# A change to a kernel

A Trainium2 kernel in raw Bass. Each change is traced through the code before it is run; then its result is given, and at the end why.

## The inputs

The reference program's inputs, by name, type and shape:

~~~text
dense_ctx: float32 [512, 16]
ids: int32 [512, 64]
tbl_0: float32 [1000, 16]
tbl_1: float32 [1250, 16]
tbl_2: float32 [125000, 16]
tbl_3: float32 [1000, 16]
tbl_4: float32 [12500, 16]
tbl_5: float32 [125000, 16]
tbl_6: float32 [1250, 16]
tbl_7: float32 [125000, 16]
tbl_8: float32 [125000, 16]
tbl_9: float32 [125000, 16]
tbl_10: float32 [12500, 16]
tbl_11: float32 [1000, 16]
tbl_12: float32 [125000, 16]
tbl_13: float32 [125000, 16]
tbl_14: float32 [125000, 16]
tbl_15: float32 [1000, 16]
tbl_16: float32 [12500, 16]
tbl_17: float32 [125000, 16]
tbl_18: float32 [1250, 16]
tbl_19: float32 [1250, 16]
tbl_20: float32 [1250, 16]
tbl_21: float32 [125000, 16]
tbl_22: float32 [1000, 16]
tbl_23: float32 [125000, 16]
tbl_24: float32 [125000, 16]
tbl_25: float32 [1250, 16]
tbl_26: float32 [125000, 16]
tbl_27: float32 [1250, 16]
tbl_28: float32 [1250, 16]
tbl_29: float32 [12500, 16]
tbl_30: float32 [12500, 16]
tbl_31: float32 [12500, 16]
tbl_32: float32 [12500, 16]
tbl_33: float32 [125000, 16]
tbl_34: float32 [12500, 16]
tbl_35: float32 [12500, 16]
tbl_36: float32 [1000, 16]
tbl_37: float32 [1250, 16]
tbl_38: float32 [1000, 16]
tbl_39: float32 [12500, 16]
tbl_40: float32 [1000, 16]
tbl_41: float32 [1250, 16]
tbl_42: float32 [1250, 16]
tbl_43: float32 [1000, 16]
tbl_44: float32 [1250, 16]
tbl_45: float32 [1250, 16]
tbl_46: float32 [12500, 16]
tbl_47: float32 [12500, 16]
tbl_48: float32 [1250, 16]
tbl_49: float32 [1000, 16]
tbl_50: float32 [1000, 16]
tbl_51: float32 [12500, 16]
tbl_52: float32 [12500, 16]
tbl_53: float32 [1000, 16]
tbl_54: float32 [1000, 16]
tbl_55: float32 [1000, 16]
tbl_56: float32 [1000, 16]
tbl_57: float32 [1250, 16]
tbl_58: float32 [1000, 16]
tbl_59: float32 [1000, 16]
tbl_60: float32 [1250, 16]
tbl_61: float32 [1250, 16]
tbl_62: float32 [1250, 16]
tbl_63: float32 [1250, 16]
W_top1: float32 [400, 512]
b_top1: float32 [512]
W_top2: float32 [512, 256]
b_top2: float32 [256]
W_top3: float32 [256, 1]
L0_rec_W0: float32 [128, 4096]
L0_rec_b0: float32 [128]
L0_rec_W1: float32 [128, 8192]
L0_rec_b1: float32 [128]
L0_rec_W2: float32 [128, 8192]
L0_rec_b2: float32 [128]
~~~

## The kernel

This version passes the check below. Parts that the changes do not touch are left out, as marked.

~~~python
from contextlib import ExitStack
import numpy as np
import concourse.bass as bass
from concourse import mybir
F32 = mybir.dt.float32
F32R = mybir.dt.float32r
I32 = mybir.dt.int32
ALU = mybir.AluOpType
ACT = mybir.ActivationFunctionType
AX = mybir.AxisListType
P = 128
BATCH, FIELDS, EMBED, HID, DENSE = 512, 64, 16, 128, 16
COLS = 512
CHUNK_B = COLS // EMBED
CHUNKS = BATCH // CHUNK_B
HALF_B = CHUNK_B // 2
SHIFTS = 8
PAIR_SHIFTS = 4
QUAD = 4
GROUP_B = P // EMBED
BLOCKS = CHUNK_B // GROUP_B
X0_ROWS = 3 * FIELDS
X1_ROWS = HID + SHIFTS
L2_GROUPS = SHIFTS * SHIFTS // QUAD // QUAD
GROUPS = 1 + L2_GROUPS
ALL_GROUPS = CHUNKS * GROUPS
SPLIT_UNITS = 3
L1_SPLIT = SPLIT_UNITS * QUAD
L2_SPLIT = L2_GROUPS * SPLIT_UNITS * QUAD
SPLIT_TILES = L1_SPLIT + L2_SPLIT
L1_PLAIN, L2_PLAIN = QUAD, L2_GROUPS * QUAD
Z_SLOT = {0: 0, 1: 1, 3: 2}
SPLIT_SLOT = {1: 0, 3: 1, 2: 2}
L1_PAIR = {1: 0, 0: 1, 2: 2, 3: 3}
COPIES = PAIR_SHIFTS + SHIFTS
LAND_SLOTS = 3
LANDED = 2 * 16
W2_PART = 16
F_BLOCK = 8
HALF_BLOCKS = FIELDS // F_BLOCK
GRAM_BLOCKS = 2 * HALF_BLOCKS
PLAIN_BLOCKS = W2_PART // F_BLOCK
TOP1, TOP2 = 512, 256
def is_plain(k):
    return k % HALF_BLOCKS < PLAIN_BLOCKS
def splits_before(k):
    return sum(not is_plain(n) for n in range(k))
class Chunk:
    def __init__(self, n, r):
        self.n, self.r = n, r
        self.par = r % 2
    def plus(self, k):
        return Chunk(self.n, self.r + k)
    def is_(self, number):
        return isinstance(self.n, int) and 2 * self.n + self.r == number
    def count(self, per_chunk, more=0):
        if isinstance(self.n, int):
            return per_chunk * (2 * self.n + self.r) + more
        return self.n * (2 * per_chunk) + (per_chunk * self.r + more)
    def turn(self, per_turn, more=0):
        if isinstance(self.n, int):
            return per_turn * (self.n + self.r // 2) + more
        return self.n * per_turn + (per_turn * (self.r // 2) + more)
class Group:
    def __init__(self, chunk, j, k=None):
        self.chunk, self.j, self.k = chunk, j, k
        self.is_first = chunk.is_(0) and j == -1
    def count(self, per_group, more=0):
        return self.chunk.count(GROUPS * per_group, per_group * (1 + self.j) + more)
    def copies(self, more=0):
        return self.chunk.count(COPIES, PAIR_SHIFTS + self.k + more)
    def land_slot(self, n):
        return (PAIR_SHIFTS + self.k + n) % LAND_SLOTS
    def landed(self, n):
        return self.chunk.count(LANDED * COPIES // LAND_SLOTS, LANDED * ((PAIR_SHIFTS + self.k + n) // LAND_SLOTS + 1))
def layer1_group(c):
    if c.is_(0):
        return Group(c, -1, -PAIR_SHIFTS)
    if c.is_(1):
        return Group(c.plus(-1), 0, 0)
    return Group(c.plus(-1), 2, 4)
def layer2_group(c, i):
    if c.is_(0):
        return Group(c, i + 1, PAIR_SHIFTS + 2 * i)
    if i < 2 or c.is_(CHUNKS - 1):
        return Group(c, i, 2 * i)
    return Group(c, i + 1, PAIR_SHIFTS + 2 * i)
def build(nc, ids, field_info, tables, dense, w0a, w0b, w0a_split, w0b_split, w1, w1_split, w2, bias, wt1, wt1d, bt1, wt2, bt2, wt3, ident, mask, out):
    x0_scratch = nc.dram_tensor("x0_scratch", (CHUNKS, X0_ROWS, COLS), F32, kind="Internal").ap()
    x1_scratch = nc.dram_tensor("x1_scratch", (CHUNKS, X1_ROWS, COLS), F32, kind="Internal").ap()
    gram_scratch = nc.dram_tensor("gram_scratch", (HID, 2 * CHUNKS, FIELDS, HALF_B), F32, kind="Internal").ap()
    with ExitStack() as ctx:
        def sb(name, shape, dt=F32):
            return ctx.enter_context(nc.sbuf_tensor(name, shape, dt))
        def ps(name, shape):
            return ctx.enter_context(nc.psum_tensor(name, shape, F32))
        def sem(name):
            return ctx.enter_context(nc.semaphore(name))
        def sb_twice(name, other, shape):
            with nc.sbuf_tensor(other, shape, F32) as whole:
                pass
            return ctx.enter_context(nc.sbuf_tensor(name, shape, F32R)), whole
# ... lines 103 to 107 left out
        w0_sb = sb("w0_sb", [P, L1_PLAIN + 1, HID])
# ... lines 109 to 139 left out
        def gram_view(b):
            return b.rearrange("p q (h n) -> p (q h) n", h=CHUNKS // QUAD).rearrange("p c (f b) -> p c f b", f=F_BLOCK)
        gram_buffers = [gram_view(b) for b in (z[:, 0], z[:, 1], z[:, 2], x0_shift[:, 1, 0:QUAD], x0_shift[:, 1, QUAD:])]
        GRAM_BUFFERS = len(gram_buffers)
        gram_hi, gram_lo = ([gram_view(b[:, slot]) for slot in range(len(SPLIT_SLOT))] for b in (z_hi, z_lo))
        GRAM_SLOTS = len(gram_hi)
        wt2_sb = land[:, 0:2, :].rearrange("p a (h n) -> p (a h) n", h=2)
        h1, h2, y_sb = z[:, 2], z_lo_whole[:, 2], z_sq[0:1, :]
        acc1 = ps("acc1", [P, COLS])
# ... lines 149 to 169 left out
        formed = sem("formed")
        halves_formed = sem("halves_formed")
        rounded = sem("rounded")
        halves_rounded = sem("halves_rounded")
        subtracted = sem("subtracted")
        halves_split = sem("halves_split")
        used = sem("used")
# ... lines 177 to 187 left out
        def _(sp):
            def at(*offsets):
                return [x if isinstance(x, int) else sp.compute_val(x) for x in offsets]
            def wait_all(*waits):
                for s, value in [(s, at(value)[0]) for s, value in waits]:
                    sp.wait_ge(s, value)
                sp.sem_inc(sp_passed, 1)
            sp.dma_start(ids_sb, ids).then_inc(ids_in, 16)
            sp.dma_start(info_sb[:, :], field_info).then_inc(ids_in, 16)
            sp.dma_start(w_whole[:, 0:L1_SPLIT, :], w0a_split).then_inc(w0_in, 16)
            sp.dma_start(w0b_split_stage, w0b_split).then_inc(w0_in, 16)
            sp.dma_start(w0_sb[:, :, :], w0a).then_inc(w0_in, 16)
            sp.dma_start(w0b_stage, w0b).then_inc(w0_in, 16)
            sp.dma_start(w_whole[:, L1_SPLIT:, :], w1_split).then_inc(w1_split_in, 16)
            for t, s in ((bias_sb, bias), (ident_sb, ident), (mask_sb, mask)):
                sp.dma_start(t[:, :], s).then_inc(const_in, 16)
            sp.dma_start(w1_sb[:, :, :], w1).then_inc(w1_in, 16)
            def store_x0(c):
                offsets = at(*(c.count(X0_ROWS * COLS, s * (COLS // 2)) for s in range(2)))
                wait_all((gathered[c.par], c.turn(16 * HALF_B, 16 * HALF_B)))
                for s in range(2):
                    src = emb[s * FIELDS:(s + 1) * FIELDS, c.par, :].rearrange("p (r n) -> p r n", r=1)
                    dst = bass.AP(x0_scratch.tensor, offsets[s],
                                  [[COLS, FIELDS], [FIELDS * COLS, 3], [1, COLS // 2]])
                    sp.dma_start(dst, src.to_broadcast([FIELDS, 3, COLS // 2])).then_inc(x0_stored[c.par], 16)
            def load_copies(c, first, end, loaded, *waits):
                offset, = at(c.count(X0_ROWS * COLS, first * SHIFTS * COLS))
                wait_all(*waits)
                sp.dma_start(x0_shift[:, c.par, first:end], bass.AP(
                    x0_scratch.tensor, offset,
                    [[COLS, P], [SHIFTS * COLS, end - first], [1, COLS]])).then_inc(loaded[c.par], 16)
            def load_x0(c):
                waits = [(x0_stored[c.par], c.turn(32, 32))]
                if not (c.is_(0) or c.is_(1)):
                    waits.append((halves_formed, Group(c.plus(-2), 4).count(2, 2)))
                load_copies(c, 1, 5, x0_loaded, *waits)
            def load_x0_rest(c):
                load_copies(c, 5, SHIFTS, x0_rest_loaded)
            def load_x0_base(c):
                if c.is_(0) or c.is_(1):
                    load_copies(c, 0, 1, x0_rest_loaded)
                else:
                    load_copies(c, 0, 1, x0_rest_loaded,
                                (x0_turned, c.count(1, -1)))
# ... lines 232 to 244 left out
            def store_x1(c):
                offsets = at(c.count(X1_ROWS * COLS), c.count(X1_ROWS * COLS, HID * COLS))
                wait_all((x1_ready, c.count(1, 1)))
                for offset, n in zip(offsets, (HID, SHIFTS)):
                    sp.dma_start(bass.AP(x1_scratch.tensor, offset, [[COLS, n], [1, COLS]]),
                                 x1[0:n, :]).then_inc(x1_stored, 16)
            def load_shift(c, i):
                g, n = layer2_group(c, i // 2), i % 2
                offset, = at(c.count(X1_ROWS * COLS, i * COLS))
                waits = [(copied, g.copies(n - LAND_SLOTS + 1))]
                if i == 0:
                    waits.append((x1_stored, c.count(32, 32)))
                wait_all(*waits)
                sp.dma_start(land[:, g.land_slot(n), :], bass.AP(
                    x1_scratch.tensor, offset, [[COLS, P], [1, COLS]])).then_inc(landed[g.land_slot(n)], LANDED)
            def store_gram(c, half):
                offset, = at(c.count(2 * FIELDS * HALF_B, half * FIELDS * HALF_B))
                wait_all((gram_staged, c.count(BLOCKS, 2 * half + 2)))
                sp.dma_start(bass.AP(gram_scratch.tensor, offset,
                                     [[2 * CHUNKS * FIELDS * HALF_B, HID], [1, FIELDS * HALF_B]]),
                             gram[:, :, :].rearrange("p f b -> p (f b)")).then_inc(gram_stored, 16)
            def round_(c, near_end=False):
                prev, nxt = c.plus(-1), c.plus(1)
                load_x0(nxt)
                load_x0_rest(nxt)
                load_pair(nxt, 0)
                load_pair(nxt, 1)
                load_x0_base(nxt)
                if not c.is_(1):
                    store_gram(c.plus(-2), 1)
                load_pair(nxt, 2)
                load_pair(nxt, 3)
                for i in range(4, SHIFTS):
                    load_shift(c, i)
                store_gram(prev, 0)
                store_x1(nxt)
                for i in range(LAND_SLOTS):
                    load_shift(nxt, i)
                load_shift(nxt, 3)
                if not near_end:
                    store_x0(c.plus(2))
# ... lines 286 to 311 left out
            store_x0(c0.plus(2))
            round_(c1)
            with sp.Fori(0, (CHUNKS - 4) // 2) as n:
                round_(Chunk(n, 2))
                round_(Chunk(n, 3))
            end = Chunk(0, CHUNKS - 1)
            round_(end.plus(-1), near_end=True)
            for par in range(2):
                sp.wait_ge(x0_stored[par], 16 * CHUNKS)
            sp.dma_start(dense_sb, dense).then_inc(top_in, 16)
            sp.wait_ge(halves_formed, Group(end.plus(-1), 4).count(2, 2))
            sp.wait_ge(x0_turned, CHUNKS - 1)
            sp.dma_start(wt1_sb, wt1).then_inc(top_in, 16)
            sp.dma_start(wt1d_sb, wt1d).then_inc(top_in, 16)
            sp.dma_start(w2_parts[0], w2[:, 0:W2_PART, :]).then_inc(w2_in[0], 16)
            def load_gram(k):
                half, fb = k // HALF_BLOCKS, k % HALF_BLOCKS
                sp.dma_start(gram_buffers[k % GRAM_BUFFERS].rearrange("p c f b -> p c (f b)"), bass.AP(
                    gram_scratch.tensor, (half * CHUNKS * FIELDS + fb * F_BLOCK) * HALF_B,
                    [[2 * CHUNKS * FIELDS * HALF_B, HID], [FIELDS * HALF_B, CHUNKS], [1, F_BLOCK * HALF_B]],
                )).then_inc(gram_loaded[k % GRAM_BUFFERS], 16)
            def reload_gram(k):
                old = k - GRAM_BUFFERS
                if is_plain(old):
                    sp.wait_ge(gram_used, old + 1)
                else:
                    sp.wait_ge(gram_split, splits_before(old) + 1)
                load_gram(k)
            def load_w2(part, groups_used):
                sp.wait_ge(used, Group(end, groups_used).count(4))
                sp.dma_start(w2_parts[part], w2[:, part * W2_PART:(part + 1) * W2_PART, :]).then_inc(w2_in[part], 16)
            for i in range(4, SHIFTS - 1):
                load_shift(end, i)
            store_gram(end.plus(-2), 1)
            load_shift(end, SHIFTS - 1)
            load_w2(1, 1)
            load_w2(2, 2)
            store_gram(end.plus(-1), 0)
            load_w2(3, 3)
            sp.wait_ge(copied, CHUNKS * COPIES)
            sp.dma_start(wt2_sb, wt2).then_inc(wt2_in, 16)
            sp.wait_ge(gram_stored, 2 * 16 * (CHUNKS - 2))
            sp.wait_ge(used, QUAD * ALL_GROUPS)
            load_gram(0)
            store_gram(end.plus(-1), 1)
            load_gram(1)
            load_gram(2)
            store_gram(end, 0)
# ... lines 360 to 374 left out
        def _(pool):
            def begin_gathers(c):
                pool.wait_ge(rows_copied, c.count(1, 1))
                pool.sem_inc(gather_begun, 1)
            def gather(c, js):
                for j in js:
                    pool.indirect_dma_start(
                        out=emb[:, c.par, j * EMBED:(j + 1) * EMBED], out_offset=None, in_=tables,
                        in_offset=bass.IndirectOffsetOnAxis(ap=rows_chunk[:, c.par, j:j + 1], axis=0),
                    ).then_inc(gathered[c.par], 16)
            def low_part(g, pos):
                slot = SPLIT_SLOT[pos]
                pool.wait_ge(rounded, g.count(2, (pos + 1) // 2))
                pool.tensor_tensor(z_lo[:, slot], z[:, Z_SLOT[pos]], z_hi[:, slot].bitcast(F32),
                                   ALU.subtract).then_inc(subtracted, 1)
            def round_(c, look_up=True, groups=GROUPS):
                done = 0
                for j in range(groups):
                    for pos in (1, 3):
                        low_part(Group(c, j), pos)
                        if look_up and done == 0:
                            begin_gathers(c.plus(2))
                        if look_up:
                            upto = -(-HALF_B * (2 * j + pos // 2 + 1) // (2 * groups))
                            gather(c.plus(2), range(done, upto))
                            done = upto
            for c in (Chunk(0, 0), Chunk(0, 1)):
                begin_gathers(c)
                gather(c, range(HALF_B))
            low_part(layer1_group(Chunk(0, 0)), 3)
            with pool.Fori(0, (CHUNKS - 2) // 2) as n:
                round_(Chunk(n, 0))
                round_(Chunk(n, 1))
            round_(Chunk(0, CHUNKS - 2), look_up=False)
            round_(Chunk(0, CHUNKS - 1), look_up=False, groups=L2_GROUPS)
        @block.vector
        def _(dve):
            dve.wait_ge(ids_in, 32)
            for part, cols in enumerate((slice(0, 2 * HALF_B), slice(2 * HALF_B, CHUNKS * HALF_B))):
                step = 3 * part
                dve.tensor_scalar(ids_tmp[:, cols], ids_sb[:, cols], 0.0, info_sb[:, 0:1], ALU.is_lt, ALU.mult).then_inc(rows_step, 1)
                dve.wait_ge(rows_step, step + 1)
# ... lines 417 to 421 left out
            dve.wait_ge(w0_in, 64)
            w0_flat = w0_sb[:, :, :].rearrange("p t o -> p (t o)")
            dve.tensor_tensor(w_whole[:, 0:L1_SPLIT, :], w_whole[:, 0:L1_SPLIT, :], w0b_split_stage, ALU.add).then_inc(w0_summed, 1)
            dve.tensor_tensor(w0_flat, w0_flat, w0b_stage, ALU.add).then_inc(w0_summed, 1)
            def split_weights(step, tiles):
                dve.wait_ge(w_rounded, step)
                dve.tensor_tensor(w_lo[:, tiles, :], w_whole[:, tiles, :], w_hi[:, tiles, :].bitcast(F32),
                                  ALU.subtract).then_inc(w_split, 1)
            split_weights(1, slice(0, L1_SPLIT))
            split_weights(2, slice(L1_SPLIT, SPLIT_TILES))
            dve.wait_ge(const_in, 48)
            dve.tensor_scalar(bias3_sb[:, :], bias_sb[:, 2:3], float(EMBED), None, ALU.mult).then_inc(bias3_ready, 1)
            dve.wait_ge(w0_summed, 2)
            def times(bank, tiles, x0_tiles):
                return operand[bank][:, :].rearrange("p (q n) -> p q n", q=1).to_broadcast([P, tiles, COLS]), x0_tiles
            def form(g, pos, bank, x0_tiles):
                if not g.is_first:
                    if pos == 0:
                        dve.wait_ge(used, g.count(4, -3))
                    else:
                        dve.wait_ge(subtracted, g.count(2, -2 + (pos + 1) // 2))
                dve.tensor_tensor(z[:, Z_SLOT[pos]], *times(bank, QUAD, x0_tiles), ALU.mult).then_inc(formed, 1)
            def form_half(g, half, bank, x0_tiles):
                if not g.is_first or half:
                    dve.wait_ge(halves_split, g.count(2, half))
                dve.tensor_tensor(z_ps[:, :, :], *times(bank, 2, x0_tiles), ALU.mult).then_inc(halves_formed, 1)
            def split_half(g, half):
                dve.wait_ge(halves_rounded, g.count(2, half + 1))
                tiles = slice(2 * half, 2 * half + 2)
                dve.tensor_tensor(z_lo[:, SPLIT_SLOT[2], tiles], z_ps[:, :, :],
                                  z_hi[:, SPLIT_SLOT[2], tiles].bitcast(F32), ALU.subtract).then_inc(halves_split, 1)
            def layer1(c, pos, half=None):
                g, pair = layer1_group(c), L1_PAIR[pos]
                if half != 1:
                    dve.wait_ge(copied, g.copies(pair + 1))
                if pair == 0:
                    dve.wait_ge(x0_loaded[c.par], c.turn(16, 16))
                if half is None:
                    form(g, pos, pair % 2, x0_shift[:, c.par, 1:5])
                else:
                    form_half(g, half, pair % 2, x0_shift[:, c.par, 1 + 2 * half:3 + 2 * half])
            def layer2(c, i, pos, half=None):
                g = layer2_group(c, i)
                if pos in (1, 2) and half != 1:
                    dve.wait_ge(copied, g.copies(pos // 2 + 1))
                if i == 0 and pos == 1:
                    dve.wait_ge(x0_rest_loaded[c.par], c.turn(32, 32))
                tile = QUAD * (pos % 2)
                if half is None:
                    form(g, pos, pos // 2, x0_shift[:, c.par, tile:tile + QUAD])
                else:
                    form_half(g, half, pos // 2, x0_shift[:, c.par, tile + 2 * half:tile + 2 * half + 2])
            def form_block(c, b):
                if b == 0:
                    dve.wait_ge(x0_turned, c.count(1, 1))
                if not (c.is_(0) and b < 2):
                    dve.wait_ge(gram_done, c.count(BLOCKS, b - 1))
                dve.tensor_tensor(
                    blocks[:, b % 2], x0t_ps[:, b:b + 1, :].to_broadcast([P, GROUP_B, FIELDS]),
                    mask_sb[:, :].rearrange("p (b f) -> p b f", f=1).to_broadcast([P, GROUP_B, FIELDS]),
                    ALU.mult).then_inc(block_ready, 1)
            def sum1(c):
                dve.wait_ge(x1_ready, c.count(1, 1))
                dve.tensor_reduce(sums[:, 0, bass.ds(c.count(CHUNK_B), CHUNK_B)],
                                  x1[:, :].rearrange("p (b d) -> p b d", d=EMBED), AX.X, ALU.add).then_inc(sum1_ready, 1)
            def sum2(c):
                dve.wait_ge(x2_ready, c.count(1, 1))
                dve.tensor_reduce(sums[:, 1, bass.ds(c.count(CHUNK_B), CHUNK_B)],
                                  x2[:, :].rearrange("p (b d) -> p b d", d=EMBED), AX.X, ALU.add).then_inc(sum2_ready, 1)
            def layer2_middle(c, i):
                layer2(c, i, 2, half=0)
                layer2(c, i, 3)
                split_half(layer2_group(c, i), 0)
                layer2(c, i, 2, half=1)
            def layer1_middle(c):
                layer1(c, 2, half=0)
                layer1(c, 3)
                split_half(layer1_group(c), 0)
                layer1(c, 2, half=1)
            def round_(c):
                prev, nxt = c.plus(-1), c.plus(1)
                layer2_middle(c, 0)
                layer2(c, 1, 1)
                split_half(layer2_group(c, 0), 1)
                sum1(c)
                layer2(c, 1, 0)
                layer2_middle(c, 1)
                form_block(prev, 0)
                layer1(nxt, 1)
                split_half(layer2_group(c, 1), 1)
                sum2(prev)
                layer1(nxt, 0)
                form_block(prev, 1)
                layer1_middle(nxt)
                form_block(prev, 2)
                layer2(c, 2, 1)
                split_half(layer1_group(nxt), 1)
                layer2(c, 2, 0)
                layer2_middle(c, 2)
                layer2(c, 3, 1)
                split_half(layer2_group(c, 2), 1)
                layer2(c, 3, 0)
                layer2_middle(c, 3)
                form_block(prev, 3)
                layer2(nxt, 0, 1)
                split_half(layer2_group(c, 3), 1)
                layer2(nxt, 0, 0)
# ... lines 529 to 531 left out
            layer1(c0, 0)
            dve.wait_ge(rounded, 1)
            dve.tensor_tensor(z_lo[:, SPLIT_SLOT[1]], z[:, Z_SLOT[1]], z_hi[:, SPLIT_SLOT[1]].bitcast(F32),
                              ALU.subtract).then_inc(subtracted, 1)
            layer1_middle(c0)
            split_half(g0, 1)
# ... lines 538 to 579 left out
            sum2(end)
            def split_w2(part):
                tiles = slice((part - 1) * W2_PART, part * W2_PART)
                dve.wait_ge(w2_rounded, part)
                dve.tensor_tensor(w_lo[:, tiles, :], w_whole[:, tiles, :], w_hi[:, tiles, :].bitcast(F32),
                                  ALU.subtract).then_inc(w2_split, 1)
# ... lines 586 to 590 left out
            for k in range(GRAM_BLOCKS):
                if not is_plain(k):
                    n = splits_before(k)
                    dve.wait_ge(gram_rounded, n + 1)
# ... lines 595 to 597 left out
        def _(act):
            def to_bank(g, n, bank, released=None):
                slot = g.land_slot(n)
                act.wait_ge(landed[slot], g.landed(n))
                if released is not None:
                    act.wait_ge(*released)
                act.activation(operand[bank][:, :], land[:, slot, :], ACT.Copy).then_inc(copied, 1)
            def released_by_layer2(g, bank):
                return (formed, g.count(3, 2)) if bank == 0 else (halves_formed, g.count(2, 2))
            def released_by_layer1(g, bank):
                return (halves_formed, g.count(2, 2)) if bank == 0 else (formed, g.count(3, 3))
            def take_rows(c):
                if c.is_(0) or c.is_(2):
                    act.wait_ge(rows_ready, 1 if c.is_(0) else 2)
                if not (c.is_(0) or c.is_(1)):
                    act.wait_ge(x0_stored[c.par], c.turn(32))
                    act.sem_inc(rows_free, 1)
                act.activation(rows_chunk[:, c.par, :], rows[:, bass.ds(c.count(HALF_B), HALF_B)], ACT.Copy).then_inc(rows_copied, 1)
            def round_unit(g, pos):
                act.wait_ge(formed, g.count(3, pos))
                if not g.is_first:
                    act.wait_ge(used, g.count(4, pos - 3))
                act.activation(z_hi[:, SPLIT_SLOT[pos]], z[:, Z_SLOT[pos]], ACT.Copy).then_inc(rounded, 1)
            def round_half(g, half):
                act.wait_ge(halves_formed, g.count(2, half + 1))
                if not g.is_first:
                    if half == 0:
                        act.wait_ge(half_used, g.count(1))
                    else:
                        act.wait_ge(used, g.count(4, -1))
                act.activation(z_hi[:, SPLIT_SLOT[2], 2 * half:2 * half + 2], z_ps[:, :, :], ACT.Copy).then_inc(halves_rounded, 1)
            def square(c):
                if not c.is_(0):
                    act.wait_ge(used, layer1_group(c.plus(-1)).count(4, 1))
                act.activation(z_sq[:, :], land[0:FIELDS, layer1_group(c).land_slot(0), :], ACT.Square).then_inc(squared, 1)
            def take_x1(c):
                act.wait_ge(used, layer1_group(c).count(4, 4))
                if not c.is_(0):
                    act.wait_ge(x1_stored, c.count(32))
                    act.wait_ge(sum1_ready, c.count(1))
                act.activation(x1[:, :], acc1[:, :], ACT.Identity, bias=bias_sb[:, 0:1]).then_inc(x1_ready, 1)
            def take_x2(c):
                act.wait_ge(used, layer2_group(c, 3).count(4, 4))
                if not c.is_(0):
                    act.wait_ge(sum2_ready, c.count(1))
                    act.wait_ge(x2_turned, c.count(1))
                act.activation(x2[:, :], acc2[:, :], ACT.Identity, bias=bias_sb[:, 1:2]).then_inc(x2_ready, 1)
            def take_x2t(c):
                act.wait_ge(x2_turned, c.count(1, 1))
                if not c.is_(0):
                    act.wait_ge(gram_done, c.count(BLOCKS))
                act.activation(x2t[:, :], turn_gram_ps[:, :], ACT.Copy).then_inc(x2t_ready, 1)
            def take_gram(c, b):
                act.wait_ge(gram_done, c.count(BLOCKS, b + 1))
                if b % 2 == 0 and not (c.is_(0) and b == 0):
                    act.wait_ge(gram_stored, c.count(32, 16 * (b // 2)))
                act.activation(gram[:, :, b % 2 * GROUP_B:(b % 2 + 1) * GROUP_B].rearrange("p f b -> p b f"),
                               turn_gram_ps[:, :].rearrange("p (b f) -> p b f", f=FIELDS), ACT.Copy).then_inc(gram_staged, 1)
            def round_(c, look_up=True):
                prev, nxt = c.plus(-1), c.plus(1)
                a, b, m, d, e, f = (layer2_group(c, 0), layer2_group(c, 1), layer1_group(nxt),
                                    layer2_group(c, 2), layer2_group(c, 3), layer2_group(nxt, 0))
                to_bank(b, 0, 0, released_by_layer2(a, 0))
                if look_up:
                    take_rows(c.plus(2))
                round_half(a, 0)
                take_x2(prev)
                round_unit(a, 3)
                if not c.is_(1):
                    take_gram(c.plus(-2), 3)
                round_half(a, 1)
                to_bank(b, 1, 1, released_by_layer2(a, 1))
                round_unit(b, 1)
                to_bank(m, 0, 0, released_by_layer2(b, 0))
                round_half(b, 0)
                take_x2t(prev)
                round_unit(b, 3)
                square(nxt)
                round_half(b, 1)
                to_bank(m, 1, 1, released_by_layer2(b, 1))
                to_bank(m, 2, 0, (formed, m.count(3, 1)))
                round_unit(m, 1)
                to_bank(m, 3, 1, (formed, m.count(3, 2)))
                round_half(m, 0)
                take_gram(prev, 0)
                round_unit(m, 3)
                to_bank(d, 0, 0, released_by_layer1(m, 0))
                round_half(m, 1)
                to_bank(d, 1, 1, released_by_layer1(m, 1))
                round_unit(d, 1)
                to_bank(e, 0, 0, released_by_layer2(d, 0))
                round_half(d, 0)
                round_unit(d, 3)
                take_x1(nxt)
                take_gram(prev, 1)
                round_half(d, 1)
                to_bank(e, 1, 1, released_by_layer2(d, 1))
                round_unit(e, 1)
                round_half(e, 0)
                to_bank(f, 0, 0, released_by_layer2(e, 0))
                round_unit(e, 3)
                take_gram(prev, 2)
                round_half(e, 1)
                to_bank(f, 1, 1, released_by_layer2(e, 1))
                round_unit(f, 1)
            c0, c1 = Chunk(0, 0), Chunk(0, 1)
            g0, g1 = layer1_group(c0), layer1_group(c1)
            take_rows(c0)
            take_rows(c1)
            act.wait_ge(w0_summed, 1)
            act.activation(w_hi[:, 0:L1_SPLIT, :], w_whole[:, 0:L1_SPLIT, :], ACT.Copy).then_inc(w_rounded, 1)
            act.wait_ge(w1_split_in, 16)
            act.activation(w_hi[:, L1_SPLIT:, :], w_whole[:, L1_SPLIT:, :], ACT.Copy).then_inc(w_rounded, 1)
            to_bank(g0, 0, 0)
            to_bank(g0, 1, 1)
            square(c0)
            to_bank(g0, 2, 0, (formed, 1))
            round_unit(g0, 1)
            to_bank(g0, 3, 1, (formed, 2))
            round_half(g0, 0)
            round_unit(g0, 3)
            round_half(g0, 1)
            take_rows(c0.plus(2))
            to_bank(g1, 0, 0, released_by_layer1(g0, 0))
            to_bank(g1, 1, 1, released_by_layer1(g0, 1))
            square(c1)
            act.wait_ge(const_in, 48)
            to_bank(g1, 2, 0, (formed, g1.count(3, 1)))
            round_unit(g1, 1)
            take_x1(c0)
            to_bank(g1, 3, 1, (formed, g1.count(3, 2)))
            round_half(g1, 0)
            round_unit(g1, 3)
            round_half(g1, 1)
            first = layer2_group(c0, 0)
            to_bank(first, 0, 0, released_by_layer1(g1, 0))
            to_bank(first, 1, 1, released_by_layer1(g1, 1))
            round_unit(first, 1)
            for i in range(L2_GROUPS):
                g = layer2_group(c0, i)
                after = layer2_group(c0, i + 1) if i < L2_GROUPS - 1 else layer2_group(c1, 0)
                to_bank(after, 0, 0, released_by_layer2(g, 0))
                round_half(g, 0)
                round_unit(g, 3)
                if i == 0:
                    take_x1(c1)
                round_half(g, 1)
                to_bank(after, 1, 1, released_by_layer2(g, 1))
                round_unit(after, 1)
            round_(c1)
            with act.Fori(0, (CHUNKS - 4) // 2) as n:
                round_(Chunk(n, 2))
                round_(Chunk(n, 3))
            end = Chunk(0, CHUNKS - 1)
            prev = end.plus(-1)
            round_(prev, look_up=False)
            for i in range(L2_GROUPS):
                g = layer2_group(end, i)
                after = layer2_group(end, i + 1) if i < L2_GROUPS - 1 else None
                if after:
                    to_bank(after, 0, 0, released_by_layer2(g, 0))
# ... lines 759 to 776 left out
            take_gram(prev, 3)
            def round_w2(part):
                tiles = slice((part - 1) * W2_PART, part * W2_PART)
                act.wait_ge(w2_in[part], 16)
                act.activation(w_hi[:, tiles, :], w_whole[:, tiles, :], ACT.Copy).then_inc(w2_rounded, 1)
            def round_gram(k):
                if is_plain(k):
                    return
                n = splits_before(k)
                act.wait_ge(gram_loaded[k % GRAM_BUFFERS], 16 * (k // GRAM_BUFFERS + 1))
                if n >= GRAM_SLOTS:
                    act.wait_ge(gram_used, 1 + [j for j in range(k) if not is_plain(j)][n - GRAM_SLOTS])
                act.activation(gram_hi[n % GRAM_SLOTS], gram_buffers[k % GRAM_BUFFERS], ACT.Copy).then_inc(gram_rounded, 1)
            round_w2(1)
# ... lines 791 to 804 left out
            act.wait_ge(top_in, 6 * 16)
            for m, bank in enumerate((acc1[:, :], operand[0][:, :], operand[1][:, :], z_ps[:, 0, :])):
                act.wait_ge(top1_done, m + 1)
                act.activation(h1[:, m, :], bank, ACT.Relu, bias=bt1_sb[:, m:m + 1]).then_inc(h1_ready, 1)
            for m, bank in enumerate((turn_gram_ps[:, :], x0t_ps[:, :, :].rearrange("p b f -> p (b f)"))):
                act.wait_ge(top2_done, m + 1)
                act.activation(h2[:, m, :], bank, ACT.Relu, bias=bt2_sb[:, m:m + 1]).then_inc(h2_ready, 1)
            act.wait_ge(top3_done, 1)
            act.activation(y_sb, acc2[0:1, :], ACT.Copy).then_inc(y_ready, 1)
        @block.tensor
        def _(pe):
            def float_unit(g, acc, weights, tile0, start=False):
                pe.wait_ge(formed, g.count(3, 2))
                for q in range(QUAD):
                    mm = pe.matmul(acc[:, :], weights[:, tile0 + q, :], z[:, Z_SLOT[0], q, :], start=start and q == 0, stop=False)
                mm.then_inc(used, 1)
            def split_tile(acc, tile, slot, q, stop):
                for n, (w, zz) in enumerate(((w_hi, z_hi), (w_hi, z_lo), (w_lo, z_hi))):
                    mm = pe.matmul(acc[:, :], w[:, tile, :], zz[:, slot, q, :], start=False, stop=stop and n == 2)
                return mm
            def split_unit(g, pos, acc, tile0, stop=False):
                pe.wait_ge(subtracted, g.count(2, (pos + 1) // 2))
                for q in range(QUAD):
                    mm = split_tile(acc, tile0 + q, SPLIT_SLOT[pos], q, stop and q == QUAD - 1)
                mm.then_inc(used, 1)
            def halves_unit(g, acc, tile0):
                for half, done in enumerate((half_used, used)):
                    pe.wait_ge(halves_split, g.count(2, half + 1))
                    for q in (2 * half, 2 * half + 1):
                        mm = split_tile(acc, tile0 + q, SPLIT_SLOT[2], q, False)
                    mm.then_inc(done, 1)
            def layer1(c):
                g = layer1_group(c)
                pe.wait_ge(squared, c.count(1, 1))
                if not c.is_(0):
                    pe.wait_ge(x1_ready, c.count(1))
                pe.matmul(acc1[:, :], w0_sb[0:FIELDS, L1_PLAIN, :], z_sq[:, :], start=True, stop=False)
                float_unit(g, acc1, w0_sb, 0)
                split_unit(g, 1, acc1, 0)
                halves_unit(g, acc1, QUAD)
                split_unit(g, 3, acc1, 2 * QUAD, stop=True)
            def layer2(c, i, positions):
                g = layer2_group(c, i)
                for pos in positions:
                    tile0 = L1_SPLIT + (SPLIT_UNITS * i + pos - 1) * QUAD
                    if pos == 0:
                        if i == 0 and not c.is_(0):
                            pe.wait_ge(x2_ready, c.count(1))
                        float_unit(g, acc2, w1_sb, QUAD * i, start=i == 0)
                    elif pos == 2:
                        halves_unit(g, acc2, tile0)
                    else:
                        if i == L2_GROUPS - 1 and pos == 3 and not c.is_(0):
                            pe.wait_ge(block_ready, c.count(BLOCKS))
                        split_unit(g, pos, acc2, tile0, stop=i == L2_GROUPS - 1 and pos == 3)
            def turn_x0(c):
                for b in range(BLOCKS):
                    t = pe.transpose(x0t_ps[:, b, :], x0_shift[0:FIELDS, c.par, 0, b * P:(b + 1) * P],
                                     ident_sb[0:FIELDS, 0:FIELDS])
                t.then_inc(x0_turned, 1)
            def turn_x2(c):
                if not c.is_(0):
                    pe.wait_ge(gram_staged, c.count(BLOCKS))
                pe.wait_ge(x2_ready, c.count(1, 1))
                for b in range(BLOCKS):
                    t = pe.transpose(turn_gram_ps[:, b * P:(b + 1) * P], x2[:, b * P:(b + 1) * P], ident_sb[:, :])
                t.then_inc(x2_turned, 1)
            def gram_of(c, b):
                if b == 0:
                    pe.wait_ge(x2t_ready, c.count(1, 1))
                else:
                    pe.wait_ge(gram_staged, c.count(BLOCKS, b))
                pe.wait_ge(block_ready, c.count(BLOCKS, b + 1))
                pe.matmul(turn_gram_ps[:, :], x2t[:, b * P:(b + 1) * P],
                          blocks[:, b % 2].rearrange("p b f -> p (b f)"), start=True, stop=True).then_inc(gram_done, 1)
            def round_(c, last=False):
                prev = c.plus(-1)
                layer2(c, 0, (0, 1))
                turn_x2(prev)
                layer2(c, 0, (2, 3))
                layer2(c, 1, (0,))
                gram_of(prev, 0)
                layer2(c, 1, (1, 2, 3))
                if not last:
                    layer1(c.plus(1))
                layer2(c, 2, (0,))
                gram_of(prev, 1)
                layer2(c, 2, (1, 2, 3))
                layer2(c, 3, (0,))
                gram_of(prev, 2)
                layer2(c, 3, (1, 2, 3))
                turn_x0(c)
                gram_of(prev, 3)
# ... lines 898 to 916 left out
            def top1_begin(m):
                pe.matmul(top_banks[m], wt1d_sb[:, m * P:(m + 1) * P], dense_sb, start=True, stop=False)
                pe.matmul(top_banks[m], wt1_sb[:, 0, m * P:(m + 1) * P], sums[:, 0, :], start=False, stop=False)
# ... lines 920 to 923 left out
            def layer3(k):
# ... lines 925 to 933 left out
                else:
# ... lines 935 to 938 left out
                    for f in range(F_BLOCK):
                        tile = (fb - PLAIN_BLOCKS) * F_BLOCK + f
                        for m, (w, g) in enumerate(((w_hi, gram_hi), (w_hi, gram_lo), (w_lo, gram_hi))):
                            mm = pe.matmul(acc, w[:, tile, :], g[slot][:, :, f, :], start=False,
                                           stop=last and f == F_BLOCK - 1 and m == 2)
                mm.then_inc(gram_used, 1)
            top1_begin(0)
            turn_x2(end)
# ... lines 947 to 961 left out
            for m in range(TOP1 // P):
                pe.matmul(top_banks[m], wt1_sb[:, 2, m * P:(m + 1) * P], sums[:, 2, :],
                          start=False, stop=True).then_inc(top1_done, 1)
            pe.wait_ge(wt2_in, 16)
            for m, bank in enumerate((turn_gram_ps[:, :], x0t_ps[:, :, :].rearrange("p b f -> p (b f)"))):
                for k in range(TOP1 // P):
                    if m == 0:
                        pe.wait_ge(h1_ready, k + 1)
                    mm = pe.matmul(bank, wt2_sb[:, k, m * P:(m + 1) * P], h1[:, k, :],
                                   start=k == 0, stop=k == TOP1 // P - 1)
                mm.then_inc(top2_done, 1)
            for k in range(TOP2 // P):
                pe.wait_ge(h2_ready, k + 1)
                mm = pe.matmul(acc2[0:1, :], wt3_sb[:, k:k + 1], h2[:, k, :], start=k == 0, stop=k == TOP2 // P - 1)
            mm.then_inc(top3_done, 1)
def shift_rows():
    p, i, k = np.meshgrid(np.arange(P), np.arange(SHIFTS), np.arange(SHIFTS), indexing="ij")
    return ((p + i) % HID) * FIELDS + (p + SHIFTS * k) % FIELDS
def pair_fields():
    p, m, k = np.meshgrid(np.arange(P), np.arange(PAIR_SHIFTS), np.arange(1, 5), indexing="ij")
    f = (p + m + PAIR_SHIFTS * (p >= FIELDS)) % FIELDS
    g = (p + SHIFTS * k) % FIELDS
    return f.reshape(P, 16), g.reshape(P, 16)
def kernel(**inputs):
    import concourse.bacc as bacc
    from concourse.bass_utils import run_bass_kernel_spmd as run
    a = {k: np.asarray(v) for k, v in inputs.items()}
    table_list = [a[f"tbl_{f}"] for f in range(FIELDS)]
    sizes = np.array([t.shape[0] for t in table_list])
    first_row = np.concatenate([[0], np.cumsum(sizes)[:-1]])
    info = np.tile(np.stack([sizes, sizes - 1, first_row], axis=1), (2, 1)).astype(np.float32)
    ids = a["ids"].reshape(CHUNKS, 2, HALF_B, FIELDS).transpose(1, 3, 0, 2).reshape(P, CHUNKS * HALF_B)
    w0 = a["L0_rec_W0"]
    f, g = pair_fields()
    once = (f - g) % FIELDS == FIELDS // 2
    pairs = w0[:, f * FIELDS + g].transpose(1, 2, 0).reshape(P, 1, QUAD, QUAD * HID)
    pairs_turned = w0[:, g * FIELDS + f].transpose(1, 2, 0)
    pairs_turned[once] = 0
    pairs_turned = pairs_turned.reshape(P, 1, QUAD, QUAD * HID)
    squares = np.zeros((P, HID), np.float32)
    squares[0:FIELDS] = w0[:, np.arange(FIELDS) * (FIELDS + 1)].T
    w1 = a["L0_rec_W1"][:, shift_rows().reshape(P, -1)].transpose(1, 2, 0).reshape(P, L2_GROUPS, QUAD, QUAD * HID)
    w2 = a["L0_rec_W2"].reshape(HID, HID, FIELDS).transpose(1, 2, 0)
    arrays = {
        "ids": ids, "field_info": info, "tables": np.concatenate(table_list, axis=0), "dense": a["dense_ctx"].T,
        "w0a": np.concatenate([pairs[:, :, 1].reshape(P, -1), squares], axis=1).reshape(P, L1_PLAIN + 1, HID),
        "w0b": np.concatenate([pairs_turned[:, :, 1].reshape(P, -1), np.zeros_like(squares)], axis=1),
        "w0a_split": pairs[:, :, [0, 2, 3]].reshape(P, L1_SPLIT, HID), "w0b_split": pairs_turned[:, :, [0, 2, 3]].reshape(P, L1_SPLIT, HID),
        "w1": w1[:, :, 0].reshape(P, L2_PLAIN, HID), "w1_split": w1[:, :, 1:].reshape(P, L2_SPLIT, HID), "w2": w2,
        "bias": np.stack([a["L0_rec_b0"], a["L0_rec_b1"], a["L0_rec_b2"]], axis=1),
        "wt1": a["W_top1"][0:3 * HID].reshape(3, P, TOP1).transpose(1, 0, 2), "wt1d": a["W_top1"][3 * HID:],
        "bt1": a["b_top1"].reshape(TOP1 // P, P).T, "wt2": a["W_top2"].reshape(TOP1 // P, P, TOP2).transpose(1, 0, 2),
        "bt2": a["b_top2"].reshape(TOP2 // P, P).T, "wt3": a["W_top3"].reshape(TOP2 // P, P).T,
        "ident": np.eye(P, dtype=np.float32),
        "mask": (np.arange(P)[:, None] // EMBED == np.arange(GROUP_B)[None, :]).astype(np.float32),
    }
    arrays = {k: np.ascontiguousarray(v) for k, v in arrays.items()}
    nc = bacc.Bacc("TRN2", target_bir_lowering=False, num_devices=1)
    aps = {k: nc.dram_tensor(f"in_{k}", v.shape, mybir.dt.from_np(v.dtype), kind="ExternalInput").ap()
           for k, v in arrays.items()}
    out = nc.dram_tensor("out_y", (BATCH, 1), F32, kind="ExternalOutput").ap()
# ... lines 1023 to 1026 left out
~~~

## The check

Each version is built for the chip and then run in the instruction-level simulator with its race detector on. The run must end, and the outputs must be finite and agree with the reference within bounds. A version can fail by a data race, a semaphore race, a deadlock, NaN or inf, wrong values, a read of memory that it has not written, or a refusal by the build. The simulator fills memory that was never written with NaN and refuses most reads of bytes that still belong to an earlier tile.

## Change 1, to the kernel above

~~~diff
--- before.py
+++ after.py
@@ -25,10 +25,10 @@
 GROUPS = 1 + L2_GROUPS
 ALL_GROUPS = CHUNKS * GROUPS
 SPLIT_UNITS = 3
-L1_SPLIT = SPLIT_UNITS * QUAD
+L1_SPLIT = 2 * QUAD
 L2_SPLIT = L2_GROUPS * SPLIT_UNITS * QUAD
 SPLIT_TILES = L1_SPLIT + L2_SPLIT
-L1_PLAIN, L2_PLAIN = QUAD, L2_GROUPS * QUAD
+L1_PLAIN, L2_PLAIN = 2 * QUAD, L2_GROUPS * QUAD
 Z_SLOT = {0: 0, 1: 1, 3: 2}
 SPLIT_SLOT = {1: 0, 3: 1, 2: 2}
 L1_PAIR = {1: 0, 0: 1, 2: 2, 3: 3}
@@ -65,8 +65,17 @@
     def __init__(self, chunk, j, k=None):
         self.chunk, self.j, self.k = chunk, j, k
         self.is_first = chunk.is_(0) and j == -1
+        self.last_chunk = chunk.is_(CHUNKS - 1)
+        if chunk.is_(0):
+            self.is_layer1, self.after_layer1 = j < 1, j in (0, 1)
+        else:
+            self.is_layer1, self.after_layer1 = (not self.last_chunk and j == n for n in (2, 3))
     def count(self, per_group, more=0):
         return self.chunk.count(GROUPS * per_group, per_group * (1 + self.j) + more)
+    def units(self, more=0):
+        if self.chunk.is_(0):
+            return 2 * (1 + self.j) - min(1 + self.j, 2) + more
+        return self.chunk.count(2 * GROUPS - 1, 2 * (1 + self.j) - 1 - (self.j > 2 and not self.last_chunk) + more)
     def copies(self, more=0):
         return self.chunk.count(COPIES, PAIR_SHIFTS + self.k + more)
     def land_slot(self, n):
@@ -337,8 +346,8 @@
                 else:
                     sp.wait_ge(gram_split, splits_before(old) + 1)
                 load_gram(k)
-            def load_w2(part, groups_used):
-                sp.wait_ge(used, Group(end, groups_used).count(4))
+            def load_w2(part, groups_used, units_used=0):
+                sp.wait_ge(used, Group(end, groups_used).count(4, units_used))
                 sp.dma_start(w2_parts[part], w2[:, part * W2_PART:(part + 1) * W2_PART, :]).then_inc(w2_in[part], 16)
             for i in range(4, SHIFTS - 1):
                 load_shift(end, i)
@@ -347,7 +356,7 @@
             load_w2(1, 1)
             load_w2(2, 2)
             store_gram(end.plus(-1), 0)
-            load_w2(3, 3)
+            load_w2(3, 3, units_used=2)
             sp.wait_ge(copied, CHUNKS * COPIES)
             sp.dma_start(wt2_sb, wt2).then_inc(wt2_in, 16)
             sp.wait_ge(gram_stored, 2 * 16 * (CHUNKS - 2))
@@ -384,14 +393,15 @@
                     ).then_inc(gathered[c.par], 16)
             def low_part(g, pos):
                 slot = SPLIT_SLOT[pos]
-                pool.wait_ge(rounded, g.count(2, (pos + 1) // 2))
+                pool.wait_ge(rounded, g.units((pos + 1) // 2))
                 pool.tensor_tensor(z_lo[:, slot], z[:, Z_SLOT[pos]], z_hi[:, slot].bitcast(F32),
                                    ALU.subtract).then_inc(subtracted, 1)
             def round_(c, look_up=True, groups=GROUPS):
                 done = 0
                 for j in range(groups):
                     for pos in (1, 3):
-                        low_part(Group(c, j), pos)
+                        if not (pos == 3 and Group(c, j).is_layer1):
+                            low_part(Group(c, j), pos)
                         if look_up and done == 0:
                             begin_gathers(c.plus(2))
                         if look_up:
@@ -401,10 +411,11 @@
             for c in (Chunk(0, 0), Chunk(0, 1)):
                 begin_gathers(c)
                 gather(c, range(HALF_B))
-            low_part(layer1_group(Chunk(0, 0)), 3)
-            with pool.Fori(0, (CHUNKS - 2) // 2) as n:
-                round_(Chunk(n, 0))
-                round_(Chunk(n, 1))
+            round_(Chunk(0, 0))
+            round_(Chunk(0, 1))
+            with pool.Fori(0, (CHUNKS - 4) // 2) as n:
+                round_(Chunk(n, 2))
+                round_(Chunk(n, 3))
             round_(Chunk(0, CHUNKS - 2), look_up=False)
             round_(Chunk(0, CHUNKS - 1), look_up=False, groups=L2_GROUPS)
         @block.vector
@@ -438,8 +449,10 @@
                 if not g.is_first:
                     if pos == 0:
                         dve.wait_ge(used, g.count(4, -3))
+                    elif pos == 3 and g.after_layer1:
+                        dve.wait_ge(used, g.count(4, -2))
                     else:
-                        dve.wait_ge(subtracted, g.count(2, -2 + (pos + 1) // 2))
+                        dve.wait_ge(subtracted, g.units(-1 if pos == 1 and not g.after_layer1 else 0))
                 dve.tensor_tensor(z[:, Z_SLOT[pos]], *times(bank, QUAD, x0_tiles), ALU.mult).then_inc(formed, 1)
             def form_half(g, half, bank, x0_tiles):
                 if not g.is_first or half:
@@ -616,7 +629,10 @@
             def round_unit(g, pos):
                 act.wait_ge(formed, g.count(3, pos))
                 if not g.is_first:
-                    act.wait_ge(used, g.count(4, pos - 3))
+                    if pos == 1:
+                        act.wait_ge(used, g.count(4, -1 if g.after_layer1 else -2))
+                    elif not g.after_layer1:
+                        act.wait_ge(used, g.count(4))
                 act.activation(z_hi[:, SPLIT_SLOT[pos]], z[:, Z_SLOT[pos]], ACT.Copy).then_inc(rounded, 1)
             def round_half(g, half):
                 act.wait_ge(halves_formed, g.count(2, half + 1))
@@ -624,7 +640,7 @@
                     if half == 0:
                         act.wait_ge(half_used, g.count(1))
                     else:
-                        act.wait_ge(used, g.count(4, -1))
+                        act.wait_ge(used, g.count(4, 0 if g.after_layer1 else -1))
                 act.activation(z_hi[:, SPLIT_SLOT[2], 2 * half:2 * half + 2], z_ps[:, :, :], ACT.Copy).then_inc(halves_rounded, 1)
             def square(c):
                 if not c.is_(0):
@@ -680,7 +696,6 @@
                 to_bank(m, 3, 1, (formed, m.count(3, 2)))
                 round_half(m, 0)
                 take_gram(prev, 0)
-                round_unit(m, 3)
                 to_bank(d, 0, 0, released_by_layer1(m, 0))
                 round_half(m, 1)
                 to_bank(d, 1, 1, released_by_layer1(m, 1))
@@ -715,7 +730,6 @@
             round_unit(g0, 1)
             to_bank(g0, 3, 1, (formed, 2))
             round_half(g0, 0)
-            round_unit(g0, 3)
             round_half(g0, 1)
             take_rows(c0.plus(2))
             to_bank(g1, 0, 0, released_by_layer1(g0, 0))
@@ -727,7 +741,6 @@
             take_x1(c0)
             to_bank(g1, 3, 1, (formed, g1.count(3, 2)))
             round_half(g1, 0)
-            round_unit(g1, 3)
             round_half(g1, 1)
             first = layer2_group(c0, 0)
             to_bank(first, 0, 0, released_by_layer1(g1, 0))
@@ -813,25 +826,25 @@
             act.activation(y_sb, acc2[0:1, :], ACT.Copy).then_inc(y_ready, 1)
         @block.tensor
         def _(pe):
-            def float_unit(g, acc, weights, tile0, start=False):
-                pe.wait_ge(formed, g.count(3, 2))
+            def float_unit(g, acc, weights, tile0, pos=0, start=False):
+                pe.wait_ge(formed, g.count(3, 2 if pos == 0 else 3))
                 for q in range(QUAD):
-                    mm = pe.matmul(acc[:, :], weights[:, tile0 + q, :], z[:, Z_SLOT[0], q, :], start=start and q == 0, stop=False)
+                    mm = pe.matmul(acc[:, :], weights[:, tile0 + q, :], z[:, Z_SLOT[pos], q, :], start=start and q == 0, stop=False)
                 mm.then_inc(used, 1)
             def split_tile(acc, tile, slot, q, stop):
                 for n, (w, zz) in enumerate(((w_hi, z_hi), (w_hi, z_lo), (w_lo, z_hi))):
                     mm = pe.matmul(acc[:, :], w[:, tile, :], zz[:, slot, q, :], start=False, stop=stop and n == 2)
                 return mm
             def split_unit(g, pos, acc, tile0, stop=False):
-                pe.wait_ge(subtracted, g.count(2, (pos + 1) // 2))
+                pe.wait_ge(subtracted, g.units((pos + 1) // 2))
                 for q in range(QUAD):
                     mm = split_tile(acc, tile0 + q, SPLIT_SLOT[pos], q, stop and q == QUAD - 1)
                 mm.then_inc(used, 1)
-            def halves_unit(g, acc, tile0):
+            def halves_unit(g, acc, tile0, stop=False):
                 for half, done in enumerate((half_used, used)):
                     pe.wait_ge(halves_split, g.count(2, half + 1))
                     for q in (2 * half, 2 * half + 1):
-                        mm = split_tile(acc, tile0 + q, SPLIT_SLOT[2], q, False)
+                        mm = split_tile(acc, tile0 + q, SPLIT_SLOT[2], q, stop and q == QUAD - 1)
                     mm.then_inc(done, 1)
             def layer1(c):
                 g = layer1_group(c)
@@ -840,9 +853,9 @@
                     pe.wait_ge(x1_ready, c.count(1))
                 pe.matmul(acc1[:, :], w0_sb[0:FIELDS, L1_PLAIN, :], z_sq[:, :], start=True, stop=False)
                 float_unit(g, acc1, w0_sb, 0)
+                float_unit(g, acc1, w0_sb, QUAD, pos=3)
                 split_unit(g, 1, acc1, 0)
-                halves_unit(g, acc1, QUAD)
-                split_unit(g, 3, acc1, 2 * QUAD, stop=True)
+                halves_unit(g, acc1, QUAD, stop=True)
             def layer2(c, i, positions):
                 g = layer2_group(c, i)
                 for pos in positions:
@@ -1004,9 +1017,9 @@
     w2 = a["L0_rec_W2"].reshape(HID, HID, FIELDS).transpose(1, 2, 0)
     arrays = {
         "ids": ids, "field_info": info, "tables": np.concatenate(table_list, axis=0), "dense": a["dense_ctx"].T,
-        "w0a": np.concatenate([pairs[:, :, 1].reshape(P, -1), squares], axis=1).reshape(P, L1_PLAIN + 1, HID),
-        "w0b": np.concatenate([pairs_turned[:, :, 1].reshape(P, -1), np.zeros_like(squares)], axis=1),
-        "w0a_split": pairs[:, :, [0, 2, 3]].reshape(P, L1_SPLIT, HID), "w0b_split": pairs_turned[:, :, [0, 2, 3]].reshape(P, L1_SPLIT, HID),
+        "w0a": np.concatenate([pairs[:, :, [1, 3]].reshape(P, -1), squares], axis=1).reshape(P, L1_PLAIN + 1, HID),
+        "w0b": np.concatenate([pairs_turned[:, :, [1, 3]].reshape(P, -1), np.zeros_like(squares)], axis=1),
+        "w0a_split": pairs[:, :, [0, 2]].reshape(P, L1_SPLIT, HID), "w0b_split": pairs_turned[:, :, [0, 2]].reshape(P, L1_SPLIT, HID),
         "w1": w1[:, :, 0].reshape(P, L2_PLAIN, HID), "w1_split": w1[:, :, 1:].reshape(P, L2_SPLIT, HID), "w2": w2,
         "bias": np.stack([a["L0_rec_b0"], a["L0_rec_b1"], a["L0_rec_b2"]], axis=1),
         "wt1": a["W_top1"][0:3 * HID].reshape(3, P, TOP1).transpose(1, 0, 2), "wt1d": a["W_top1"][3 * HID:],
~~~

### Trace

1. The diff, hunk by hunk.
 - Constants: `L1_SPLIT` 12→8, `L1_PLAIN` 4→8, `SPLIT_TILES` 60→56.
 - `Group`: flags `is_layer1`, `after_layer1`, `last_chunk`; new `units()` for `rounded` and `subtracted`.
 - SP: `load_w2(3, 3, units_used=2)` on `used`.
 - Pool: `low_part` waits `g.units`; pos 3 skipped in layer-1 groups; the early g0 pos 3 call removed; chunks 0 and 1 unrolled.
 - DVE: `form` waits for `z` slots 1 and 2.
 - ACT: `round_unit` and `round_half` waits; three `round_unit(.., 3)` calls removed.
 - PE: `float_unit` takes `pos`; `halves_unit` takes `stop`; layer 1 order is now 0, 3, 1, 2.
 - Host: `w0a`, `w0b` and the split arrays regrouped.

2. Group order. GROUPS = 5, CHUNKS = 16. Chunk 0 has j = -1 (layer 1 of c0), 0 (layer 1 of c1), then 1..4 layer 2. Chunks 1..14 have j = 0, 1 layer 2, 2 layer 1, 3, 4 layer 2. Chunk 15 has j = 0..3. The flags give layer 1 as `j < 1` in chunk 0 and `j == 2` otherwise, and none in chunk 15; successors are (0, 1) and 3. `is_` is False for a register chunk, and the register chunks that a `Group` is built from reach at most 14, so the general branch is the right one for them.

3. Does `units()` match the increments (one per layer-1 group, two per layer-2 group)? Chunk 0: j = -1, 0, 1, 2, 3, 4 gives 0, 1, 2, 4, 6, 8, ending at 10. Chunk 1: 9+1 = 10, then 12, 14, then 9+8-1-1 = 15, 17, ending at 19. Chunk 2 j = 0: 18+1 = 19. Chunk 15 j = 0: 136 = 10 + 14·9; then 138, 140, 142 with no layer-1 deduction. All agree.

4. Pool calls. g0 pos 1 is subtracted by DVE after `dve.wait_ge(rounded, 1)`. Pool then starts at Group(0,0) pos 1, waiting `rounded` ≥ 2. Chunks 0, 1 unrolled, 6 trips cover 2..13, then 14 and 15: none lost. The gather statements stay outside the new `if`, so `done` reaches HALF_B as before. Could the two engines' increments of `subtracted` be unordered? Rounded 2 needs `formed` from g1 pos 1, and that form waits `subtracted` ≥ `units(0)` = 1, the DVE increment. Ordered.

5. `z` slots before reuse. Slot 0: `used` count(4,-3), the first unit in both orders. Slot 1 after layer 2: `units(-1)`, the pos 1 subtraction; after layer 1: `units(0)`, its only one. Slot 2 after layer 2: `units(0)`, pos 3 subtracted, which follows ACT's read through `rounded`. Slot 2 after layer 1: PE reads it as the second unit, and `used` count(4,-2) is exactly that. For g1 this is `used` ≥ 2.

6. `z_hi`/`z_lo` slot 0. After layer 2 PE reads it second: -2. After layer 1 it is third: -1. Pool's `z_lo` write follows `rounded`, so it inherits the wait.

7. `z_hi` slot 1 after layer 1 has no wait: is the last layer-2 reader (group b, pos 3) finished? ACT ran `round_unit(d, 1)` earlier, which waited `used` ≥ d.count(4,-1). That is three units into m, beyond b's fourth. Pool inherits it through `rounded`. For the first layer-2 group there is no earlier PE reader. The suspicion closes on `-1 if g.after_layer1 else -2`.

8. Slot 2, halves. Half 0: `half_used` g.count(1), one per group. Half 1: third unit of layer 2 (-1), fourth of layer 1 (0), as written. `split_half` follows `halves_rounded`.

9. PE. The pos 3 float unit waits `formed` count(3, 3); DVE forms 1, 0, 3, so the third is pos 3. `stop` falls on q = 3, n = 2 of the last unit; `start` stays on the squares matmul. The operands are F32 SBUF tensors into PSUM `acc1`. `take_x1` waits all four units. `square` waits unit 1, which is issued after the squares matmul, and the Trainium skill's TensorE page has matmuls complete in program order.

10. Deadlock? Middle round: ACT `round_unit(d, 1)` needs m's third unit, so m pos 1 subtracted. That needs `round_unit(m, 1)`, earlier on ACT, and formed 3, in `layer1_middle`. Its form waits b's pos 3 subtraction, available. `round_half(d, 1)` needs m's fourth unit, hence `split_half(m, 1)`; DVE runs it right after `layer2(c, 2, 1)`, needing `round_half(m, 1)`, already issued. DVE pos 3 of d needs m's second unit, which needs only formed 3 and the unchanged `squared` and `x1_ready`. Start: `take_x1(c0)` needs `used` = 4, and `split_half(g0, 1)` directly follows `layer1_middle(c0)`. `round_unit(first, 1)` needs 7, `round_half(first, 1)` needs 8; the DVE lines for g1 are partly left out, but the printed pattern supplies both. No cycle in the printed lines.

11. Removed ACT rounding: the following `to_bank(d, 0, 0, ...)` and `to_bank(d, 1, 1, ...)` carry explicit `halves_formed` and `formed` releases, so no bank relied on the removed wait.

12. Weights. Pos 0 is pair 1, pos 3 is pair 3: `[1, 3]` gives w0_sb tiles 0..3 and 4..7, squares at tile 8; 1024+128 = 1152 = 9·128. Split `[0, 2]` gives pos 1 at tile 0 and pos 2 at tile 4, matching `halves_unit(g, acc1, QUAD)`. Turned weights use the same selection.

13. W2 reuse of `w_hi`/`w_lo`. Layer-2 groups now occupy 8..19, 20..31, 32..43, 44..55. Part 1 (0..15) needs i = 0 done; part 2 (16..31) needs i = 1; part 3 (32..47) needs i = 2 and tiles 44..47, i = 3 pos 1. Unit order 0, 1 makes `units_used=2` exact. The 48 tiles fit in 56. The final `used` wait is still 4·80.

14. Staging. `w0b` grows from 640 to 1152 elements per partition. The declarations of `w0b_stage`, `w0b_split_stage` and `w_whole` are left out, so their shapes and any aliasing cannot be checked. `w0_sb` grows by 2 KiB while split tensors sized by `SPLIT_TILES` would shrink by the same each. DVE's `w0_summed` wait precedes every form, which orders PE's reads of the new w0_sb tiles.

15. Weighing. No fault appears in the printed lines. The riskiest new access is the unguarded `z_hi` slot 1 write after a layer-1 group, closed by the preceding `round_unit(d, 1)` wait at -1; next is W2 part 3, closed by `units_used=2`. The residual risk lies in the unseen staging declarations. The forecast is a pass.

Verdict before the run: it passes the check (chance of passing: 88 in 100).

### Result

The version passed the check. It also gave the right result on a Trainium2 chip.

## Why change 1 passed

A near version failed with a data race:

~~~text
RaceCondition: Single-core race (core 0)
READ(z) without proper synchronization with prior op WRITE(z) which is DVE instruction #33, but this READ is only synchronized with DVE instructions through #30.
Prior Instruction I-1184 : DVE TensorTensor wait:S[used]>=6 out=[dt.float32@z_set+4096:[[6144, 128], [1, 2048]]] in=[dt.float32@operand_odd_set:[[512, 128], [0, 4], [1, 512]], dt.float32@x0_shift_set+2048:[[8192, 128], [1, 2048]]] op=AluOpType.mult  update:S[formed]++1
[cut]
~~~

From that version to this one:

~~~diff
--- before.py
+++ after.py
@@ -347,6 +347,6 @@
                     sp.wait_ge(gram_split, splits_before(old) + 1)
                 load_gram(k)
-            def load_w2(part, groups_used):
-                sp.wait_ge(used, Group(end, groups_used).count(4))
+            def load_w2(part, groups_used, units_used=0):
+                sp.wait_ge(used, Group(end, groups_used).count(4, units_used))
                 sp.dma_start(w2_parts[part], w2[:, part * W2_PART:(part + 1) * W2_PART, :]).then_inc(w2_in[part], 16)
             for i in range(4, SHIFTS - 1):
@@ -357,5 +357,5 @@
             load_w2(2, 2)
             store_gram(end.plus(-1), 0)
-            load_w2(3, 3)
+            load_w2(3, 3, units_used=2)
             sp.wait_ge(copied, CHUNKS * COPIES)
             sp.dma_start(wt2_sb, wt2).then_inc(wt2_in, 16)
@@ -412,7 +412,9 @@
                 begin_gathers(c)
                 gather(c, range(HALF_B))
-            with pool.Fori(0, (CHUNKS - 2) // 2) as n:
-                round_(Chunk(n, 0))
-                round_(Chunk(n, 1))
+            round_(Chunk(0, 0))
+            round_(Chunk(0, 1))
+            with pool.Fori(0, (CHUNKS - 4) // 2) as n:
+                round_(Chunk(n, 2))
+                round_(Chunk(n, 3))
             round_(Chunk(0, CHUNKS - 2), look_up=False)
             round_(Chunk(0, CHUNKS - 1), look_up=False, groups=L2_GROUPS)
~~~

Layer-1 groups now give one `rounded` and one `subtracted`, not two. So `Group` must know which groups are layer 1, and chunk 0 differs (`j < 1`, against `j == 2` in chunks 1 to 14). `is_` demands `isinstance(self.n, int)`, so a register chunk can never select the chunk 0 branch. This version keeps that right with the unrolled `round_(Chunk(0, 0))` and `round_(Chunk(0, 1))`; its loop starts at `Chunk(n, 2)`.

The near version's Pool loop ran `Chunk(n, 0)` with n a register. On the first trip j = 0 is not seen as layer 1, so `low_part` pos 3 runs for a group that now has no such part. It waits `rounded` ≥ 1 + 2 = 3, which the rounding of pos 1 in group j = 1 supplies, and reads `z` slot 2.

The message's write is at `z_set+4096` (slot 2 is 2·4·512), from `x0_shift` offset 2048 (tile 4, parity 0) with `wait:S[used]>=6`. That is `count(4, -2)` at j = 1: DVE forming pos 3 of chunk 0's first layer-2 group. The reader is cut from the message, but the differing lines point to Pool: apart from its loop they change only the wait of a W2 load near the end of the kernel, and the ACT and PE reads of `z` are the same in the version that passed. The deciding rule comes from the code: a register chunk takes the general branch.

The trace in hindsight. The forecast was right. Steps 3 and 5 to 8 carry it: the counts for chunks 0, 1, 2 and 15 and the waits on reused slots all recount correctly. Step 4 is incomplete: it treats the unrolling only as coverage ("none lost") and misses that it makes chunk 0 an integer chunk. Step 2 gives the upper limit of the register chunks that a `Group` is built from, 14, but not the lower limit that matters. Step 13 does close a separate hazard: without `units_used=2`, part 3 (tiles 32 to 47) could overlap group i = 3's tiles 44 to 47; the near version had that wait too early, not run to that point. Step 14 rested on left-out staging declarations and step 10 partly on left-out DVE lines; the pass settles both for the simulator, and the chip run gave the right result.

To carry over. When a change makes semaphore counts differ by group and picks the formula with a test that works only on integer chunks, check that the groups of every special chunk are issued outside the register loop on each engine. Compare the general formula and skip flags with the true ones at the loop's first index.
